# A change to a kernel

A Trainium2 kernel in raw Bass. Each change is traced through the code before it is run; then its result is given, and at the end why.

## The inputs

The reference program's inputs, by name, type and shape:

~~~text
x: float32 [4, 1024, 256]
ctx_2048: float32 [4, 64, 512]
L0_attn_w_qkva: float32 [256, 768]
L0_attn_gamma: float32 [256]
L0_xattn_Wq: float32 [256, 1024]
L0_xattn_Wkv: float32 [512, 2048]
L0_xattn_null_kv: float32 [2, 64]
L0_xattn_Wout: float32 [1024, 256]
L0_xattn_ln_scale: float32 [256]
L0_xattn_ln_bias: float32 [256]
L0_ffn_w_gate: float32 [1024, 256]
L0_ffn_w_up: float32 [1024, 256]
L0_ffn_w_down: float32 [256, 1024]
~~~

## The kernel

This version passes the check below. Parts that the changes do not touch are left out, as marked.

~~~python
from contextlib import ExitStack
import concourse.bass as bass
from concourse import mybir
F32 = mybir.dt.float32
F32R = mybir.dt.float32r
BF16 = mybir.dt.bfloat16
I16 = mybir.dt.int16
ALU = mybir.AluOpType
ACT = mybir.ActivationFunctionType
AX = mybir.AxisListType
P = 128
MAGIC = 12582912.0
QMAX = 127.0
CLIP = 1e-5
def decoder_layer(nc, x, ctx_in, w_qkva, gamma, Wq, Wkv, null_kv, Wout, ln_scale, ln_bias,
                  w_gate, w_up, w_down, out):
    B, N, D = x.shape
    MK, CTX = ctx_in.shape[1:]
    INNER = Wq.shape[1]
    DH = null_kv.shape[1]
    H = INNER // DH
    FI = w_gate.shape[0]
    T = B * N // P
    TB = N // P
    KD = D // P
    GT = 4
    GN = GT * P
    NG = T // GT
    HC = INNER // P
    J = MK + 1
    HB = H // 2
    CC = CTX // P
    FC = FI // P
    BM = B * MK
# ... lines 35 to 37 left out
    with ExitStack() as stack:
        def sbuf(name, shape, dt=F32):
            return stack.enter_context(nc.sbuf_tensor(name, shape, dt))
        def sem(name):
            return stack.enter_context(nc.semaphore(name))
        psum = stack.enter_context(nc.psum_tensor("psum", [P, 8, 512], F32))
        def bank(b, n=512):
            return psum[:, b, 0:n]
        def banks(b, n):
            return psum[:, b:b + n, :]
        xs = sbuf("xs", [P, T, D])
        VW = sbuf("VW", [P, B, HC, D])
        NR = P
# ... lines 51 to 93 left out
        with ExitStack() as early:
            region_w = early.enter_context(nc.sbuf_tensor("region_w", [P, KD * B * H * MK], F32))
            region_a = early.enter_context(nc.sbuf_tensor("region_a", [P, GT * D + 4 * KD * GN], F32))
            w1hi = early.enter_context(nc.sbuf_tensor("w1hi", [P, KD, 3 * D], F32R))
            w1lo = early.enter_context(nc.sbuf_tensor("w1lo", [P, KD, 3 * D], F32R))
            xT1hi = early.enter_context(nc.sbuf_tensor("xT1hi", [P, 2, KD, GN], F32R))
            xT1lo = early.enter_context(nc.sbuf_tensor("xT1lo", [P, 2, KD, GN], F32R))
            region_b = early.enter_context(nc.sbuf_tensor("region_b", [P, 2048 + 9216], F32))
# ... lines 102 to 107 left out
        def carve(region, spec):
            views, at = {}, 0
            for name, n in spec:
                views[name] = region[:, at:at + n]
                at += n
            assert at <= region.shape[1], (at, region.shape)
            return views
        GD = GT * D
# ... lines 116 to 141 left out
        COPIED = 5
        WHOLE_Y = 2
        WHOLE = 4
        def slot_of(h):
            return h - h % 4 + 2 * (h % 2) + (h % 4) // 2
# ... lines 147 to 151 left out
        WN = FI * D // P
# ... lines 153 to 182 left out
        FFN_LOADS = (16 * KD, 16 * KD, 16 * FC)
# ... lines 184 to 204 left out
        yT_copied = sem("yT_copied")
        y_split = sem("y_split")
        y_plane_T = [sem(f"y_plane_T{i}") for i in range(2)]
        y_merged = sem("y_merged")
        x1_done = sem("x1_done")
        st2_done = sem("st2_done")
        mv2_done = sem("mv2_done")
        ve2_done = sem("ve2_done")
        rstd2_done = sem("rstd2_done")
        nmr2_done = sem("nmr2_done")
        ctxT_psum = sem("ctxT_psum")
        ctxT_ready = sem("ctxT_ready")
# ... lines 217 to 303 left out
        def positive(value):
            return not isinstance(value, int) or value > 0
        def registers(eng, *values):
            return [value if isinstance(value, int) else eng.to_reg(value) for value in values]
        def exists(n, count):
            return not isinstance(n, int) or 0 <= n < count
        def upto(n, count):
            return min(n, count) if isinstance(n, int) else n
        def filling(n):
            return isinstance(n, int) and 0 <= n < 5
        late_pairs = VW[:, :, HC // 2:, :].rearrange("p b c n -> p b (c n)")
        wsum = VW[:, B - 1, HC - 1, :]
        def e_of(t):
            return late_pairs[:, 2 * t:2 * t + 2, 0:HB * J] if t < 2 else \
                e2[:, t % 2, :].rearrange("p (r n) -> p r n", r=2)
        def p_of(t):
            return p2[:, 1 - t % 2, :]
        def score_bank(t):
            return 6 if t < 2 else 0
        def gate_bank(n):
            return 4 if n < T - 2 else 0
        def nh_of(t):
            return nh_end if t >= T - 6 and t % 2 == 0 else nh3
        def y_plane(u, plane):
            return a["y"][:, u * KD * GN:(u + 1) * KD * GN].bitcast(I16).rearrange("p (n s) -> p n s", s=2)[:, :, plane]
        def rows_of_y(g):
            return f["kvT"] if g < NG - 2 else a["xn"] if g < NG - 1 else f["ctx"]
        def merged_plane(g, plane):
            return rows_of_y(g).bitcast(I16).rearrange("p (t k d s) -> p k t d s", t=GT, k=KD, s=2)[:, :, :, :, plane]
        def turned_plane(plane):
            return y_planes_T[:, plane, :, :].rearrange("p (k t) d -> p k t d", k=KD)
        def half(n):
            return n >> 1
        def batch(n):
            b = n >> (TB.bit_length() - 1)
            return b if isinstance(b, int) else b.with_bounds(min_val=0, max_val=B - 1)
        def groups(step):
            for g in range(-2, NG + 2):
                step(g, g % 2)
        def steps(step):
            for n in range(T):
                step(n, n % 4)
        block = stack.enter_context(nc.Block())
        @block.sync
        def _(sp):
            def load_by_columns(i, w):
                for k in range(w.shape[1] // P):
                    at = k * w.shape[0]
                    sp.dma_start(raw[i][:, at:at + w.shape[0]].rearrange("p (o c) -> p o c", c=P),
                                 w[:, k * P:(k + 1) * P].rearrange("(o p) c -> p o c", p=P)).then_inc(ffn_loaded[i], 16)
            def weight_T(i, wT):
                sp.wait_ge(tern_ready, i + 1)
                sp.dma_start_transpose(wT[:, :, :].rearrange("p k (o c) -> p (k o) c", c=P), tern[i]).then_inc(wT_ready[i], 16)
# ... lines 357 to 385 left out
            def transpose_y(g):
                for plane in range(2):
                    sp.wait_ge(y_split, 2 * (g - WHOLE_Y) + plane + 1)
                    if g > WHOLE_Y:
                        sp.wait_ge(y_merged, 2 * (g - WHOLE_Y))
                    sp.dma_start_transpose(y_planes_T[:, plane, :, :], y_planes[:, plane, :]) \
                        .then_inc(y_plane_T[plane], 16)
            for g in range(WHOLE_Y, NG - 1):
                transpose_y(g)
# ... lines 395 to 401 left out
            def transpose_h(t):
                sp.wait_ge(nh_ready, t + 1)
                if t > 1:
                    sp.wait_ge(down_psum, t - 1)
                sp.dma_start_transpose(nhT3[t % 2], nh_of(t)).then_inc(nhT_ready[t % 2], 16)
            def transpose_z(t):
                sp.wait_ge(n3_ready, t + 1)
                if t > 1:
                    sp.wait_ge(up_psum, t - 1)
                sp.dma_start_transpose(nT3[:, t % 2, :, :], n3[:, t % 2, :]).then_inc(nT_ready[t % 2], 16)
            def store(t):
                sp.wait_ge(x3_done, t + 1)
                sp.dma_start(out_t[:, t, :], xs[:, t, :]).then_inc(stored, 16)
            def stages2_3(n, u4):
                if n == T - 1:
                    transpose_z(n - 3)
                if exists(n - 6, T):
                    transpose_h(n - 6)
                if n < T - 1 and exists(n - 3, T):
                    transpose_z(n - 3)
                if n < T - 1 and exists(n - 7, T):
                    store(n - 7)
# ... lines 424 to 442 left out
        def _(pool):
            pool.memset(expo[:, 0:GT], -0.5).then_inc(consts_set, 1)
            pool.memset(expo[:, GT:2 * GT], 0.5).then_inc(consts_set, 1)
            pool.memset(ident[:, :], 0.0).then_inc(ident_set, 1)
            pool.memset(ident16[:, :], 0.0).then_inc(ident_set, 1)
            pool.wait_ge(ident_set, 2)
            for t in (ident, ident16):
                pool.affine_select(out=t[:, :], in_=t[:, :], compare_op=ALU.not_equal, fill=1.0, base=0,
                                   pattern=[[-1, P]], channel_multiplier=1).then_inc(ident_set, 1)
            pool.memset(ones[:, :], 1.0).then_inc(consts_set, 1)
            pool.memset(ones_r[:, :].bitcast(F32), 1.0).then_inc(consts_set, 1)
            pool.memset(nvsel[:, :], 0.0).then_inc(nvsel_zero, 1)
            pool.wait_ge(consts_set, 2)
            def rounded(i):
                pool.wait_ge(wrecip_done, 1)
                pool.tensor_scalar(raw[i], raw[i], wrecip[:, (2, 3, 0)[i]:(2, 3, 0)[i] + 1], MAGIC, ALU.mult, ALU.add) \
                    .then_inc(magic_added, 1)
                pool.wait_ge(magic_added, i + 1)
                pool.tensor_scalar(raw[i], raw[i], 1.0, -MAGIC, ALU.mult, ALU.add).then_inc(round_done, 1)
            def split_context():
                pool.wait_ge(q_psum, NG)
                pool.wait_ge(ctxT_ready, 1)
                pool.tensor_copy(ctxThi, ctxT).then_inc(ctxT_hi_ready, 1)
                pool.wait_ge(ctxT_hi_ready, 1)
                pool.tensor_tensor(ctxTlo, ctxT, ctxThi.bitcast(F32), ALU.subtract).then_inc(ctxT_lo_ready, 1)
            def split_kvw(i):
                w = (wk if i < HC else wv)[:, :, (i % HC) * P:(i % HC + 1) * P]
                pool.wait_ge(wk_loaded if i < HC else wv_loaded, 16)
                if i > WHOLE + 1:
                    pool.wait_ge(fT_psum, i - 1)
                pool.tensor_copy(kvwhi[:, i % 2, :, :], w).then_inc(kvw_hi, 1)
                pool.wait_ge(kvw_hi, i - WHOLE + 1)
                pool.tensor_tensor(kvwlo[:, i % 2, :, :], w, kvwhi[:, i % 2, :, :].bitcast(F32), ALU.subtract) \
                    .then_inc(kvw_ready, 1)
            def deviation2(g):
                pool.wait_ge(ve2_done, g + 1)
                pool.tensor_tensor(rstd2[:, g * GT:(g + 1) * GT], ve2[:, :], expo[:, 0:GT], ALU.pow).then_inc(rstd2_done, 1)
            def stage1(g, u):
                if exists(g + 2, NG):
                    pool.wait_ge(pw_in_set, 2 * (g + 2) + 2)
                    pool.tensor_tensor(pw_out[:, :], pw_in[:, :], expo[:, :], ALU.pow).then_inc(pw_done, 1)
                if g == NG:
                    split_context()
                if exists(g - 2, NG - 1):
                    deviation2(g - 2)
                if exists(g - 1, WHOLE_Y):
                    pool.wait_ge(yT_copied, g)
                    rows = xs[:, (g - 1) * GT:g * GT, :]
                    pool.tensor_tensor(rows, rows, yTs, ALU.add).then_inc(x1_done, 1)
                elif exists(g - 1, COPIED):
                    for plane in range(2):
                        pool.wait_ge(y_plane_T[plane], 16 * (g - WHOLE_Y))
                        pool.tensor_copy(merged_plane(g - 1, plane), turned_plane(plane)).then_inc(y_merged, 1)
                    pool.wait_ge(y_merged, 2 * (g - WHOLE_Y))
                    rows = xs[:, (g - 1) * GT:g * GT, :]
                    pool.tensor_tensor(rows, rows, yTs, ALU.add).then_inc(x1_done, 1)
                if isinstance(g, int) and g == NG - 2:
                    pool.wait_ge(null_loaded, 64)
                    pool.tensor_scalar(nulls_neg[:, :], nulls[:, :], -1.0, 0.0, ALU.mult, ALU.add) \
                        .then_inc(nulls_negated, 1)
                    rounded(0)
                    rounded(1)
                if isinstance(g, int) and g == NG - 1:
                    rounded(2)
            groups(stage1)
            split_kvw(WHOLE)
            split_kvw(WHOLE + 1)
            for i in range(WHOLE + 2, HC + 5):
                split_kvw(i)
                if i == HC + 2:
                    deviation2(NG - 1)
            pool.wait_ge(nvsel_zero, 1)
            for row in (0, DH // 2):
                pool.tensor_copy(nvsel[:, row:row + 1], nulls[:, 1:2]).then_inc(nv_set, 1)
            pool.wait_ge(wout_loaded, 16)
            pool.tensor_tensor(wsum, wout[:, 0, :], wout[:, 1, :], ALU.add).then_inc(wout_summed, 1)
            for pair in range(2, HC):
                pool.wait_ge(wout_summed, pair - 1)
                pool.tensor_tensor(wsum, wsum, wout[:, pair, :], ALU.add).then_inc(wout_summed, 1)
            split_kvw(HC + 5)
            def add_output(t):
                v = t % 2
                pool.wait_ge(y2_ready, t + 1)
                pool.tensor_tensor(y2[:, v, :], y2[:, v, :], ls_bc[:, :], ALU.mult).then_inc(y2_scaled, 1)
                pool.wait_ge(y2_scaled, t + 1)
                pool.tensor_tensor(y2[:, v, :], y2[:, v, :], lb_bc[:, :], ALU.add).then_inc(y2_biased, 1)
                pool.wait_ge(y2_biased, t + 1)
                pool.tensor_tensor(xs[:, t, :], xs[:, t, :], y2[:, v, :], ALU.add).then_inc(x2_done, 1)
            def probabilities(t):
                v = t % 2
                pool.wait_ge(rden_done, t + 1)
                if t > 1:
                    pool.wait_ge(pT1_psum, t - 1)
                if t < 2:
                    if t == 1:
                        pool.wait_ge(kvw_ready, 2 * HC - WHOLE)
                    for hh in range(2):
                        heads = slice(hh * HB, (hh + 1) * HB)
                        pool.tensor_tensor(p_of(t).rearrange("p (h j) -> p h j", j=MK)[:, heads, :],
                                           e_of(t)[:, hh, :].rearrange("p (h j) -> p h j", j=J)[:, :, 0:MK],
                                           rden[:, v, heads].unsqueeze(2).broadcast_to([P, HB, MK]), ALU.mult) \
                            .then_inc(*((p_ready, 1) if hh == 1 else (p_first, 1)))
                else:
                    e = e2[:, v, :].rearrange("p (h j) -> p h j", j=J)
                    pool.tensor_tensor(p_of(t).rearrange("p (h j) -> p h j", j=MK), e[:, :, 0:MK],
                                       rden[:, v, :].unsqueeze(2).broadcast_to([P, H, MK]), ALU.mult) \
                        .then_inc(p_ready, 1)
            def cast_h(t):
                pool.wait_ge(hq_done, t + 1)
                if t == T - 6:
                    pool.wait_ge(xT2_psum, T // 2)
                elif t > T - 6:
                    pool.wait_ge(nhT_ready[t % 2], 16 * (t // 2))
                elif t > 0:
                    pool.wait_ge(nhT_ready[(t - 1) % 2], 16 * ((t - 1) // 2 + 1))
                pool.tensor_copy(nh_of(t), nq3).then_inc(nh_ready, 1)
            def deviation4(t):
                u = t % 2
                pool.wait_ge(mv4_done, t + 1)
                if t > 1:
                    pool.wait_ge(z_ready, t - 1)
                pool.tensor_scalar(sc4[:, u, 0:1], mv4[:, u, 1:2], 1e-5, None, ALU.add).then_inc(ve4_done, 1)
                pool.wait_ge(ve4_done, t + 1)
                pool.tensor_tensor(sc4[:, u, 1:2], sc4[:, u, 0:1], expo[:, 0:1], ALU.pow).then_inc(rstd4_done, 1)
                pool.wait_ge(rstd4_done, t + 1)
                pool.tensor_scalar(sc4[:, u, 2:3], mv4[:, u, 0:1], sc4[:, u, 1:2], -1.0, ALU.mult, ALU.mult) \
                    .then_inc(nmr4_done, 1)
            def deviation3(t):
                u = t % 2
                pool.wait_ge(mv3_done, t + 1)
                pool.tensor_scalar(sc3[:, u, 0:1], mv3[:, u, 1:2], 1e-6, None, ALU.add).then_inc(ve3_done, 1)
                pool.wait_ge(ve3_done, t + 1)
                pool.tensor_tensor(sc3[:, u, 1:2], sc3[:, u, 0:1], expo[:, 0:1], ALU.pow).then_inc(rstd3_done, 1)
                pool.wait_ge(rstd3_done, t + 1)
                pool.tensor_scalar(sc3[:, u, 2:3], mv3[:, u, 0:1], sc3[:, u, 1:2], -1.0, ALU.mult, ALU.mult) \
                    .then_inc(nmr3_done, 1)
            def quantise_z(t):
                v = t % 2
                pool.wait_ge(qr_done, t + 1)
                pool.tensor_scalar(z3[:, v, :], z3[:, v, :], qr[:, v, 1:2], MAGIC, ALU.mult, ALU.add) \
                    .then_inc(zq_done, 1)
                pool.wait_ge(zq_done, t + 1)
                if t > 1:
                    pool.wait_ge(nT_ready[v], 16 * (t // 2))
                pool.tensor_scalar(n3[:, v, :], z3[:, v, :], 1.0, -MAGIC, ALU.mult, ALU.add).then_inc(n3_ready, 1)
            def stages2_3(n, u4):
                if exists(n - 1, T):
                    add_output(n - 1)
                if n > 0 and exists(n + 1, T):
                    probabilities(n + 1)
                if n == T - 1:
                    deviation4(n - 2)
                    quantise_z(n - 3)
                if exists(n - 6, T):
                    cast_h(n - 6)
                if n < T - 1:
                    if exists(n, T):
                        deviation3(n)
                    if exists(n - 2, T):
                        deviation4(n - 2)
                    if exists(n - 3, T):
                        quantise_z(n - 3)
            probabilities(0)
            split_kvw(2 * HC - 2)
            split_kvw(2 * HC - 1)
            probabilities(1)
            pool.wait_ge(ln_loaded, 32)
            steps(stages2_3)
            deviation4(T - 2)
            quantise_z(T - 3)
            deviation3(T - 1)
            cast_h(T - 6)
            add_output(T - 1)
            quantise_z(T - 2)
            deviation4(T - 1)
            cast_h(T - 5)
            quantise_z(T - 1)
            for t in range(T - 4, T - 1):
                cast_h(t)
        @block.scalar
        def _(act):
            act.preload_act_table(ACT.Sigmoid)
            def absum_of(i):
                act.wait_ge(ffn_loaded[i], FFN_LOADS[i])
                act.activation(tern[i], raw[i], ACT.Abs, accum_out=absum[:, i:i + 1]).then_inc(absum_done, 1)
            def merge_y(g, planes=(0, 1)):
                for plane in planes:
                    act.wait_ge(y_plane_T[plane], 16 * (g - WHOLE_Y + 1))
                    if plane == 0:
                        act.wait_ge(x1_done, g)
                    act.activation(merged_plane(g, plane), turned_plane(plane), ACT.Copy).then_inc(y_merged, 1)
            def stage1(g, u):
                v = 1 - u
                if exists(g - 1, NG) and g - 1 >= WHOLE_Y:
                    act.wait_ge(y1_done, g)
                    for plane in range(2):
                        if g - 1 > WHOLE_Y:
                            act.wait_ge(y_plane_T[plane], 16 * (g - 1 - WHOLE_Y))
                        act.activation(y_planes[:, plane, :], y_plane(v, plane), ACT.Copy).then_inc(y_split, 1)
                if exists(g - 1, WHOLE_Y):
                    act.wait_ge(yT_psum, g)
                    if positive(g - 1):
                        act.wait_ge(x1_done, g - 1)
                    act.activation(yTs, banks(6, 2).rearrange("p b (t d) -> p (b t) d", d=D), ACT.Copy) \
                        .then_inc(yT_copied, 1)
                if exists(g, NG):
                    act.wait_ge(a_psum, g + 1)
                    if positive(2 * g):
                        act.wait_ge(hid_done, 2 * g)
                    if positive(g - 1):
# ... lines 653 to 679 left out
            def put_kvT(i):
                act.wait_ge(fT_psum, i + 1)
                if positive(i - 3):
                    act.wait_ge(fold_psum, i - 3 if i - 4 < HC else HC + (i - 4 - HC) // 2 + 1)
                null = 0 if i < HC else 1
                act.activation(kvT[:, i % 4, :], bank(i % 2, BM), ACT.Identity, bias=nulls_neg[:, null:null + 1]) \
                    .then_inc(kvT_ready, 1)
# ... lines 687 to 703 left out
            def put_values_second(q):
                if q == 0:
                    act.wait_ge(wT_ready[2], 16)
                if q == 2:
                    act.wait_ge(p_ready, 2)
                act.wait_ge(fold_psum, HC + q + 1)
                for half_ in range(2):
                    act.activation(VW[:, 2:4, 2 * q + half_, :], bank(3 + 2 * half_).rearrange("p (b n) -> p b n", b=2),
                                   ACT.Copy).then_inc(vw_second, 1)
            def norm2(n, slot):
                act.activation(xn2[:, slot, :], xs[:, n, :], ACT.Identity, bias=nmr2[:, bass.ds(n, 1)],
                               scale=rstd2[:, bass.ds(n, 1)]).then_inc(xn2_ready, 1)
            def norm2_pair(q, r):
                if positive(q - 1):
                    act.wait_ge(xT2_psum, q - 1)
                norm2(2 * q, 2 * r)
                norm2(2 * q + 1, 2 * r + 1)
            def xT2_pair(q, r):
                act.wait_ge(xT2_psum, q + 1)
                if positive(4 * q - 4):
                    act.wait_ge(sim_psum, 4 * q - 4)
                act.activation(xT2hi[:, r, :, :], bank(6).rearrange("p (k n) -> p k n", k=KD), ACT.Copy) \
                    .then_inc(xT2_ready, 1)
            def norm_out(n, v):
                act.wait_ge(nmr3_done, n)
                if positive(n - 2):
                    act.wait_ge(x2_done, n - 2)
                act.activation(y2[:, v, :], bank(7, D), ACT.Identity, bias=sc3[:, v, 2:3],
                               scale=sc3[:, v, 1:2]).then_inc(y2_ready, 1)
# ... lines 733 to 741 left out
            def quantise_h(t):
                if t < T - 6:
                    act.wait_ge(qr_done, t + 3)
                else:
                    act.wait_ge(qrh_done, t - (T - 6) + 1)
                if t > 0:
                    act.wait_ge(nh_ready, t)
                act.wait_ge(h_ready, t + 1)
                act.activation(nq3, hid3[t % 2], ACT.Copy, scale=qr[:, t % 2, 0:1]).then_inc(hq_done, 1)
            def norm3(n, v):
                act.wait_ge(nmr4_done, n - 2)
                if positive(n - 4):
                    act.wait_ge(n3_ready, n - 4)
                act.activation(z3[:, v, :], xs[:, n - 3, :], ACT.Identity, bias=sc4[:, v, 2:3],
                               scale=sc4[:, v, 1:2]).then_inc(z_ready, 1)
            for i in range(HC):
                put_kvT(i + 1)
                if i == HC - 1:
                    xT2_pair(0, 0)
                put_keys_hi(i)
                if i in (1, 2):
                    merge_y(NG - 1, (i - 1,))
                if i == 5:
                    act.wait_ge(nmr2_done, 1)
                    act.wait_ge(x1_done, NG)
                    norm2_pair(0, 0)
            def exponential(t):
                act.wait_ge(shift_done, t + 1)
                act.wait_ge(sim_sub, 2 * t + 2)
                e = e_of(t) if t < 2 else e2[:, t % 2, :]
                act.activation(e, e, ACT.Exp, scale=-1.0).then_inc(exp_done, 1)
            put_kvT(HC + 1)
            put_kvT(HC + 2)
            act.preload_act_table(ACT.Exp)
            norm2_pair(1, 1)
            exponential(0)
            put_values_second(0)
            put_kvT(HC + 3)
            put_kvT(HC + 4)
            put_values_second(1)
            put_kvT(HC + 5)
            exponential(1)
            put_kvT(HC + 6)
            put_kvT(HC + 7)
            put_values_second(2)
            xT2_pair(1, 1)
            act.wait_ge(vnull_psum, 1)
            act.activation(vnull[:, :], psum[0:NR, 7, 0:D], ACT.Copy).then_inc(vnull_hi, 1)
            act.wait_ge(nmr2_done, NG)
            norm2(4, 0)
            put_values_second(3)
            def stages2_3(n, u4):
                u, v = u4 % 2, 1 - u4 % 2
                even = u4 % 2 == 0 and exists(n, T - 4)
                if n == T - 2:
                    act.preload_act_table(ACT.Silu)
                if n == T - 1:
                    silu_gate(n, v)
                if exists(n - 1, T):
                    norm_out(n, v)
                if exists(n, T):
                    act.wait_ge(pT0_psum, n + 1)
                    if positive(n):
                        act.wait_ge(out_psum, n)
                    act.activation(pT[:, 0:HC // 2, :], bank(4).rearrange("p (c n) -> p c n", n=P), ACT.Copy) \
                        .then_inc(pT0_ready, 1)
                    act.wait_ge(pT1_psum, n + 1)
                    act.activation(pT[:, HC // 2:HC, :], bank(5).rearrange("p (c n) -> p c n", n=P), ACT.Copy) \
                        .then_inc(pT1_ready, 1)
                if exists(n - 5, T) and n < T - 1:
                    silu_gate(n, v)
                if exists(n - 6, T):
                    quantise_h(n - 6)
                if exists(n - 3, T):
                    norm3(n, v)
                if exists(n, T - 5):
                    act.wait_ge(xT2_psum, (n + 1) // 2 + 1)
                    norm2(n + 5, (n + 5) % 4)
                if even:
                    xT2_pair(half(n) + 2, u4 // 2)
                if exists(n + 2, T):
                    exponential(n + 2)
            steps(stages2_3)
            norm3(T, (T - 3) % 2)
            silu_gate(T, (T - 5) % 2)
            norm3(T + 1, (T - 2) % 2)
            quantise_h(T - 6)
            silu_gate(T + 1, (T - 4) % 2)
            norm_out(T, (T - 1) % 2)
            quantise_h(T - 5)
            silu_gate(T + 2, (T - 3) % 2)
            norm3(T + 2, (T - 1) % 2)
            quantise_h(T - 4)
            silu_gate(T + 3, (T - 2) % 2)
            quantise_h(T - 3)
            silu_gate(T + 4, (T - 1) % 2)
            quantise_h(T - 2)
            act.wait_ge(last_psum, 1)
            act.wait_ge(down_psum, T - 2)
            act.activation(nhT3[(T - 1) % 2][:, 0:FC // 2, :].rearrange("p k n -> p (k n)"),
                           bank(4).bitcast(BF16)[:, 0:FI // 2], ACT.Copy).then_inc(last_T, 1)
        @block.vector
        def _(dve):
            def ternary(i):
                dve.wait_ge(round_done, i + 1)
                dve.tensor_scalar(tern[i], raw[i], 1.0, -1.0, ALU.min, ALU.max).then_inc(tern_ready, 1)
            def stats2(g):
                dve.wait_ge(x1_done, g + 1)
                for t in range(GT):
                    dve.bn_stats(st2[:, t, :], xs[:, g * GT + t, :]).then_inc(st2_done, 1)
                for t in range(GT):
                    dve.wait_ge(st2_done, GT * g + t + 1)
                    dve.bn_aggr(mv2[:, t, :], st2[:, t, :]).then_inc(mv2_done, 1)
                dve.wait_ge(mv2_done, GT * (g + 1))
                dve.tensor_scalar(ve2[:, :], mv2[:, :, 1], 1e-5, None, ALU.add).then_inc(ve2_done, 1)
            def shift2(g):
                dve.wait_ge(rstd2_done, g + 1)
                dve.scalar_tensor_tensor(out=nmr2[:, g * GT:(g + 1) * GT], in0=mv2[:, :, 0], scalar=-1.0,
                                         in1=rstd2[:, g * GT:(g + 1) * GT], op0=ALU.mult, op1=ALU.mult) \
                    .then_inc(nmr2_done, 1)
            def add_y(g):
                rows = xs[:, g * GT:(g + 1) * GT, :]
                dve.wait_ge(y_merged, 2 * (g + 1 - WHOLE_Y))
                dve.tensor_tensor(rows, rows, rows_of_y(g).rearrange("p (t d) -> p t d", t=GT), ALU.add) \
                    .then_inc(x1_done, 1)
            def query_weights():
                dve.wait_ge(wqT_psum, 2)
                dve.tensor_scalar(wqT[:, HC // 2:HC, :].rearrange("p c n -> p (c n)"),
                                  banks(4, 2).rearrange("p b n -> p (b n)"), DH ** -0.5, None, ALU.mult) \
                    .then_inc(wqT1_ready, 1)
            def xT1_lesser(g, slot):
                dve.wait_ge(xT1_hi, g + 1)
                dve.tensor_tensor(xT1lo[:, slot, :, :], banks(0, 2), xT1hi[:, slot, :, :].bitcast(F32),
                                  ALU.subtract).then_inc(xT1_ready, 1)
            def stage1(g, u):
                v = 1 - u
                if exists(g + 2, NG):
                    dve.wait_ge(x_loaded[min(g + 2, 3) if isinstance(g, int) else 3], 16)
                    for t in range(GT):
                        dve.bn_stats(st1[:, t, :], xs[:, (g + 2) * GT + t, :]).then_inc(st1_done, 1)
                    for t in range(GT):
                        count, = registers(dve, GT * (g + 2) + t + 1)
                        dve.wait_ge(consts_set, 2)
                        dve.wait_ge(st1_done, count)
                        dve.bn_aggr(mv1[:, t, :], st1[:, t, :]).then_inc(mv1_done, 1)
                    dve.wait_ge(mv1_done, GT * (g + 3))
                    dve.tensor_scalar(pw_in[:, 0:GT], mv1[:, :, 1], 1e-5, None, ALU.add).then_inc(pw_in_set, 1)
                    dve.tensor_scalar(pw_in[:, GT:2 * GT], mv1[:, :, 1], 0.0, None, ALU.max) \
                        .then_inc(pw_in_set, 1)
                if isinstance(g, int) and g == -1:
                    xT1_lesser(g + 1, v)
                if g == NG:
                    query_weights()
                if exists(g - 2, NG - 1) and g - 2 >= COPIED:
                    add_y(g - 2)
                if exists(g - 2, NG - 1):
                    stats2(g - 2)
                if exists(g + 2, NG):
                    dve.wait_ge(pw_done, g + 3)
                    dve.scalar_tensor_tensor(out=nrm[:, 0, :], in0=pw_out[:, 0:GT], scalar=D ** 0.5,
                                             in1=pw_out[:, GT:2 * GT], op0=ALU.mult, op1=ALU.mult) \
                        .then_inc(nrm_done, 1)
                    dve.wait_ge(nrm_done, 3 * (g + 2) + 1)
                    dve.tensor_scalar(nrm[:, 1, :], nrm[:, 0, :], 1e-12, None, ALU.max).then_inc(nrm_done, 1)
                    dve.wait_ge(nrm_done, 3 * (g + 2) + 2)
                    dve.reciprocal(nrm[:, 2, :], nrm[:, 1, :]).then_inc(nrm_done, 1)
                    dve.wait_ge(nrm_done, 3 * (g + 2) + 3)
                    if positive(GT * (g + 1)):
                        dve.wait_ge(xn1_done, GT * (g + 1))
                    dve.scalar_tensor_tensor(out=r1[:, u, :], in0=pw_out[:, 0:GT], scalar=D ** 0.5,
                                             in1=nrm[:, 2, :], op0=ALU.mult, op1=ALU.mult) \
                        .then_inc(r1_done, 1)
                    dve.wait_ge(r1_done, g + 3)
                    dve.scalar_tensor_tensor(out=nmr1[:, u, :], in0=mv1[:, :, 0], scalar=-1.0, in1=r1[:, u, :],
                                             op0=ALU.mult, op1=ALU.mult).then_inc(nmr1_done, 1)
                if isinstance(g, int) and g == -2:
                    for k in range(KD):
                        dve.wait_ge(w1_hi, k + 1)
                        dve.scalar_tensor_tensor(out=w1lo[:, k, :], in0=w1[:, k, :], scalar=gcol[:, k:k + 1],
                                                 in1=w1hi[:, k, :].bitcast(F32), op0=ALU.mult,
                                                 op1=ALU.subtract).then_inc(w1_split, 1)
                if isinstance(g, int) and g == NG - 1:
                    ternary(0)
                if isinstance(g, int) and g == NG:
                    ternary(2)
                if exists(g, NG):
                    dve.wait_ge(sig_ready, g + 1)
                    dve.wait_ge(kv_psum, g + 1)
                    if u == 1:
                        dve.wait_ge(hid_done, 2 * g)
                    for k in range(KD):
                        dve.tensor_tensor_scan(out=hid[:, u, k, :], data0=hid[:, u, k, :], data1=bank(4 + k),
                                               initial=hid[:, v, k, GN - 1:GN] if u == 1 else 0.0,
                                               op0=ALU.mult, op1=ALU.add).then_inc(hid_done, 1)
                if exists(g + 1, NG) and not (isinstance(g, int) and g == -1):
                    xT1_lesser(g + 1, v)
                if exists(g, NG):
                    dve.wait_ge(q_psum, g + 1)
                    dve.wait_ge(hid_done, 2 * g + 2)
                    if positive(g - 1) and g - 2 < WHOLE_Y:
                        dve.wait_ge(yT_psum, g - 1)
                    elif positive(g - 1):
                        dve.wait_ge(y_split, 2 * (g - 1 - WHOLE_Y))
                    dve.tensor_tensor(y1[:, u, :, :], banks(2, 2), hid[:, u, :, :], ALU.mult) \
                        .then_inc(y1_done, 1)
                if isinstance(g, int) and g == NG - 1:
                    ternary(1)
                if exists(g - 2, NG - 1):
                    shift2(g - 2)
                if g == 5:
                    dve.wait_ge(tot_psum, 1)
                    dve.tensor_scalar(wscale[:, 2:4], bank(6, 2), 1.0 / (FI * D), CLIP, ALU.mult, ALU.max) \
                        .then_inc(wscale_done, 1)
                    dve.tensor_scalar(wscale[:, 0:2], psum[:, 6, 2:3].broadcast_to([P, 2]), 1.0 / (FI * D), CLIP,
                                      ALU.mult, ALU.max).then_inc(wscale_done, 1)
                    dve.wait_ge(wscale_done, 2)
                    dve.reciprocal(wrecip[:, :], wscale[:, :]).then_inc(wrecip_done, 1)
            groups(stage1)
            def put_keys_lo(i):
                for half_ in range(2):
                    at = slot_of(2 * i + half_) * MK
                    dve.wait_ge(m_hi, 2 * i + half_ + 1)
                    dve.tensor_tensor(Mlo[:, :, :, at:at + MK],
                                      bank(2 + 2 * (i % 2) + half_).rearrange("p (k b j) -> p k b j", k=KD, b=B),
                                      Mhi[:, :, :, at:at + MK].bitcast(F32), ALU.subtract).then_inc(m_lo, 1)
            def put_values_first(q):
                if q == 0:
                    dve.wait_ge(wT_ready[2], 16)
                if q == 2:
                    dve.wait_ge(p_ready, 1)
                dve.wait_ge(fold_psum, HC + q + 1)
                for half_ in range(2):
                    dve.tensor_copy(VW[:, 0:2, 2 * q + half_, :], bank(2 + 2 * half_).rearrange("p (b n) -> p b n", b=2)) \
                        .then_inc(vw_first, 1)
            def xT2_lesser(q, r):
                dve.wait_ge(xT2_ready, q + 1)
                dve.tensor_tensor(xT2lo[:, r, :, :], bank(6).rearrange("p (k n) -> p k n", k=KD), xT2hi[:, r, :, :].bitcast(F32),
                                  ALU.subtract).then_inc(xT2_lo_ready, 1)
            for i in range(HC):
                if i == HC - 1:
                    xT2_lesser(0, 0)
                put_keys_lo(i)
                if i == 3:
                    add_y(NG - 1)
                if i == 4:
                    stats2(NG - 1)
                if i == HC - 1:
                    shift2(NG - 1)
            def softmax_half(n, hh, u):
                scores = bank(score_bank(n) + hh).rearrange("p (h j) -> p h j", j=MK)
                e = e_of(n)[:, hh, :].rearrange("p (h j) -> p h j", j=J)
                dve.wait_ge(sim_psum, 2 * n + hh + 1)
                if hh == 0:
                    if positive(n):
                        dve.wait_ge(shift_done, n)
                    if positive(n - 1):
                        dve.wait_ge(p_ready, n - 1)
                dve.tensor_reduce(mx[:, hh, :], scores, AX.X, ALU.max).then_inc(max_done, 1)
                dve.wait_ge(max_done, 2 * n + hh + 1)
                if hh == 1:
                    null = e_of(n).rearrange("p r (h j) -> p r h j", j=J)[:, :, :, MK]
                    dve.tensor_scalar(null, mx[:, :, :], 0.0, None, ALU.max).then_inc(shift_done, 1)
                dve.scalar_tensor_tensor(out=e[:, :, 0:MK], in0=mx[:, hh, :].unsqueeze(2).broadcast_to([P, HB, MK]),
                                         scalar=0.0, in1=scores, op0=ALU.max, op1=ALU.subtract).then_inc(sim_sub, 1)
            def exp_sum(n, slot):
                dve.wait_ge(exp_done, n + 1)
                if n < 2:
                    dve.tensor_reduce(den[:, :].rearrange("p (r h) -> p r h", r=2),
                                      e_of(n).rearrange("p r (h j) -> p r h j", j=J), AX.X, ALU.add).then_inc(den_done, 1)
                else:
                    dve.tensor_reduce(den[:, :], e2[:, slot, :].rearrange("p (h j) -> p h j", j=J), AX.X, ALU.add) \
                        .then_inc(den_done, 1)
            def exp_sum_reciprocal(n, slot):
                dve.wait_ge(den_done, n + 1)
                dve.reciprocal(rden[:, slot, :], den[:, :]).then_inc(rden_done, 1)
            for t in range(2):
                softmax_half(t, 0, t)
                softmax_half(t, 1, t)
                if t == 0:
                    put_values_first(0)
                exp_sum(t, t)
                exp_sum_reciprocal(t, t)
                if t == 0:
                    put_values_first(1)
            put_values_first(2)
            xT2_lesser(1, 1)
            dve.wait_ge(vnull_hi, 1)
            row = slice(DH // 2, DH // 2 + 1)
            dve.tensor_tensor(vnull[row, :], psum[row, 7, 0:D], vnull[row, :].bitcast(F32), ALU.subtract) \
                .then_inc(vnull_ready, 1)
            put_values_first(3)
            def hidden_layer(n, v):
                dve.wait_ge(up_psum, n - 4)
                dve.wait_ge(zw_done, n - 4)
                dve.wait_ge(silu_ready, n - 4)
                dve.scalar_tensor_tensor(out=hid3[v], in0=banks(2, 2).rearrange("p b n -> p (b n)"),
                                         scalar=hzw[:, (n - 5) % 4, 3:4], in1=hid3[v], op0=ALU.mult, op1=ALU.mult) \
                    .then_inc(h_ready, 1)
            def hidden_max(n, v):
                dve.wait_ge(h_ready, n - 4)
                dve.tensor_reduce(amax[:, v, 0:1], hid3[v], AX.X, ALU.max, apply_absolute_value=True) \
                    .then_inc(hmax_done, 1)
            def hidden_weight(t, v):
                dve.tensor_scalar(hzw[:, (t + 2) % 4, 0:1], qs[:, v, 0:1], wscale[:, 0:1], None, ALU.mult) \
                    .then_inc(hw_done, 1)
            def stats4(t):
                dve.wait_ge(x2_done, t + 1)
                if t > 1:
                    dve.wait_ge(nmr4_done, t - 1)
                dve.bn_stats(st4[:, t % 2, :], xs[:, t, :]).then_inc(st4_done, 1)
            def mean4(t):
                dve.wait_ge(st4_done, t + 1)
                dve.bn_aggr(mv4[:, t % 2, :], st4[:, t % 2, :]).then_inc(mv4_done, 1)
            def z_max(t):
                dve.wait_ge(z_ready, t + 1)
                dve.tensor_reduce(amax[:, t % 2, 1:2], z3[:, t % 2, :], AX.X, ALU.max, apply_absolute_value=True) \
                    .then_inc(zmax_done, 1)
            def scales(t, hidden_too):
                v = t % 2
                both = slice(0 if hidden_too else 1, 2)
                dve.wait_ge(zmax_done, t + 1)
                if hidden_too:
                    dve.wait_ge(hmax_done, t - 1)
                dve.tensor_scalar(qs[:, v, both], amax[:, v, both], CLIP, 1.0 / QMAX, ALU.max, ALU.mult) \
                    .then_inc(qs_done, 1)
                dve.wait_ge(qs_done, t + 1)
                dve.reciprocal(qr[:, v, both], qs[:, v, both]).then_inc(qr_done, 1)
                if hidden_too:
                    dve.tensor_tensor(hzw[:, t % 4, :].rearrange("p (r c) -> p r c", r=2),
                                      wscale[:, :].rearrange("p (r c) -> p r c", r=2),
                                      qs[:, v, :].unsqueeze(2).broadcast_to([P, 2, 2]), ALU.mult).then_inc(zw_done, 1)
                else:
                    dve.tensor_scalar(hzw[:, t % 4, 2:4], wscale[:, 2:4], qs[:, v, 1:2], None, ALU.mult) \
                        .then_inc(zw_done, 1)
            def scale_h(t):
# ... lines 1077 to 1092 left out
            def stages2_3(n, u4):
                u, v = u4 % 2, 1 - u4 % 2
                head = isinstance(n, int) and n < 5
                if exists(n + 2, T):
                    softmax_half(n + 2, 0, u)
                if head and n > 0:
                    exp_sum(n + 1, v)
                    exp_sum_reciprocal(n + 1, v)
                if exists(n + 2, T) and not filling(n):
                    softmax_half(n + 2, 1, u)
                if filling(n):
                    softmax_half(n + 2, 1, u)
                if u == 1 and exists(n, T - 3):
                    xT2_lesser(half(n) + 2, u4 // 2)
                if not head and exists(n + 1, T):
                    exp_sum(n + 1, v)
                if exists(n - 2, T):
                    stats4(n - 2)
                if not head and exists(n + 1, T):
                    exp_sum_reciprocal(n + 1, v)
                if exists(n - 2, T):
                    mean4(n - 2)
                if exists(n - 5, T):
                    hidden_layer(n, v)
                if n == T - 1:
                    z_max(n - 3)
                    scales(n - 3, False)
                if exists(n - 5, T):
                    hidden_max(n, v)
                if exists(n, T):
                    dve.wait_ge(out_psum, n + 1)
                    dve.bn_stats(st3[:, :], bank(7, D)).then_inc(st3_done, 1)
                    dve.wait_ge(st3_done, n + 1)
                    dve.bn_aggr(mv3[:, u, :], st3[:, :]).then_inc(mv3_done, 1)
                if n < T - 1:
                    if exists(n - 3, T):
                        z_max(n - 3)
                        scales(n - 3, exists(n - 5, T))
                    if exists(n - 7, T):
                        residual(n - 7)
            steps(stages2_3)
            def last_values(t):
                hidden_layer(t + 5, t % 2)
            def last_max(t):
                hidden_max(t + 5, t % 2)
# ... lines 1138 to 1182 left out
        def _(pe):
            def group(dst, terms):
                for i, (lhsT, rhs) in enumerate(terms):
                    mm = pe.matmul(dst, lhsT, rhs, start=i == 0, stop=i == len(terms) - 1)
                return mm
            pe.wait_ge(ident_set, 4)
            pe.wait_ge(consts_set, 4)
            def kv_T(i):
                if positive(i - 1):
                    pe.wait_ge(kvT_ready, i - 1)
                if i < WHOLE:
                    pe.wait_ge(ctxT_ready, 1)
                    pe.wait_ge(wk_loaded, 16)
# ... lines 1196 to 1198 left out
                pe.wait_ge(ctxT_lo_ready, 1)
                pe.wait_ge(kvw_hi, i - WHOLE + 1)
                for j, (w, c_) in enumerate(((kvwhi, ctxThi), (kvwhi, ctxTlo), (kvwlo, ctxThi))):
                    if j == 2:
                        pe.wait_ge(kvw_ready, i - WHOLE + 1)
                    for k in range(CC):
                        mm = pe.matmul(bank(i % 2, BM), w[:, i % 2, k, :], c_[:, k, :], start=j == 0 and k == 0,
# ... lines 1206 to 1268 left out
            def wq_T(part):
                for c_ in range(part * HC // 2, (part + 1) * HC // 2):
                    for k in range(KD):
                        mm = pe.transpose(psum[:, 2 + c_ // 2, (c_ % 2) * D + k * P:(c_ % 2) * D + (k + 1) * P],
                                          wq_raw[:, k, c_ * P:(c_ + 1) * P], ident[:, :])
                mm.then_inc(wqT_psum, 1)
# ... lines 1275 to 1305 left out
            def null_values():
                pe.wait_ge(nv_set, 2)
                pe.wait_ge(wout_summed, HC - 1)
                pe.matmul(psum[0:NR, 7, 0:D], nvsel[:, :], wsum, start=True, stop=True).then_inc(vnull_psum, 1)
# ... lines 1310 to 1368 left out
                def up():
                    if positive(n - 5):
                        pe.wait_ge(h_ready, n - 5)
                    for j in range(2):
                        mm = group(bank(2 + j), [(nT3[:, slot, k, :], wuT[:, k, j * 512:(j + 1) * 512]) for k in range(KD)])
                    mm.then_inc(up_psum, 1)
# ... lines 1375 to 1390 left out
            def stages2_3(n, u4):
                u, v = u4 % 2, 1 - u4 % 2
                if exists(n + 2, T):
                    scores_half(n + 2, 0, (u4 + 2) % 4, half(n + 2 - u), batch(n + 2))
                    if not filling(n):
                        scores_half(n + 2, 1, (u4 + 2) % 4, half(n + 2 - u), batch(n + 2))
                else:
                    gate_up(n, v)
                if exists(n, T):
                    if n == 0:
                        pe.wait_ge(vw_first, HC)
                        pe.wait_ge(vw_second, HC)
                    pe.wait_ge(p_ready, n + 1)
                    if positive(n):
                        pe.wait_ge(pT0_ready, n)
                    if positive(n - 5):
                        pe.wait_ge(silu_ready, min(n - 5, T - 7))
                    for i in range(HC // 2):
                        mm = pe.transpose(psum[:, 4, i * P:(i + 1) * P], p_of(n)[:, i * P:(i + 1) * P], ident[:, :])
                    mm.then_inc(pT0_psum, 1)
                    if positive(n):
                        pe.wait_ge(pT1_ready, n)
                    if positive(n - 7):
                        pe.wait_ge(x3_done, n - 7)
                    for i in range(HC // 2):
                        at = (HC // 2 + i) * P
                        mm = pe.transpose(psum[:, 5, i * P:(i + 1) * P], p_of(n)[:, at:at + P], ident[:, :])
                    mm.then_inc(pT1_psum, 1)
                if filling(n):
                    scores_half(n + 2, 1, (u4 + 2) % 4, half(n + 2 - u), batch(n + 2))
                if exists(n + 2, T) and exists(n - 5, T):
                    gate_up(n, v)
                if exists(n, T):
                    if positive(n):
                        pe.wait_ge(y2_ready, n)
                    if n == 0:
                        pe.wait_ge(vnull_ready, 1)
                    pe.matmul(bank(7, D), ones_r[:, :], vnull[:, :], start=True, stop=False)
                    pe.wait_ge(pT0_ready, n + 1)
                    for pair in range(HC // 2):
                        pe.matmul(bank(7, D), pT[:, pair, :], VW[:, batch(n), pair, :], start=False, stop=False)
                if exists(n, T):
                    pe.wait_ge(pT1_ready, n + 1)
                    for pair in range(HC // 2, HC):
                        mm = pe.matmul(bank(7, D), pT[:, pair, :], VW[:, batch(n), pair, :], start=False,
                                       stop=pair == HC - 1)
                    mm.then_inc(out_psum, 1)
                if u == 0 and exists(n, T - 4):
                    pair_T(half(n) + 2, u4 // 2)
                if exists(n - 7, T):
                    down(n - 7, n)
# ... lines 1442 to 1462 left out
_INS = ['x', 'ctx_2048', 'L0_attn_w_qkva', 'L0_attn_gamma', 'L0_xattn_Wq', 'L0_xattn_Wkv', 'L0_xattn_null_kv',
        'L0_xattn_Wout', 'L0_xattn_ln_scale', 'L0_xattn_ln_bias', 'L0_ffn_w_gate', 'L0_ffn_w_up', 'L0_ffn_w_down']
def kernel(**inputs):
# ... lines 1466 to 1471 left out
    for name in _INS:
        a = _np.ascontiguousarray(inputs[name])
        arrays[f"in_{name}_dram"] = a
        args.append(nc.dram_tensor(f"in_{name}_dram", a.shape, _mybir.dt.from_np(a.dtype), kind="ExternalInput").ap())
    shape = arrays["in_x_dram"].shape
    args.append(nc.dram_tensor("out_dram", shape, _mybir.dt.float32, kind="ExternalOutput").ap())
# ... lines 1478 to 1481 left out
~~~

## The check

Each version is built for the chip and then run in the instruction-level simulator with its race detector on. The run must end, and the outputs must be finite and agree with the reference within bounds. A version can fail by a data race, a semaphore race, a deadlock, NaN or inf, wrong values, a read of memory that it has not written, or a refusal by the build. The simulator fills memory that was never written with NaN and refuses most reads of bytes that still belong to an earlier tile.

## Change 1, to the kernel above

~~~diff
--- before.py
+++ after.py
@@ -483,8 +483,8 @@
                     pool.tensor_tensor(pw_out[:, :], pw_in[:, :], expo[:, :], ALU.pow).then_inc(pw_done, 1)
                 if g == NG:
                     split_context()
-                if exists(g - 2, NG - 1):
-                    deviation2(g - 2)
+                if g == NG or g == NG + 1:
+                    deviation2(g - NG)
                 if exists(g - 1, WHOLE_Y):
                     pool.wait_ge(yT_copied, g)
                     rows = xs[:, (g - 1) * GT:g * GT, :]
@@ -505,12 +505,10 @@
                 if isinstance(g, int) and g == NG - 1:
                     rounded(2)
             groups(stage1)
-            split_kvw(WHOLE)
-            split_kvw(WHOLE + 1)
-            for i in range(WHOLE + 2, HC + 5):
+            for i in range(WHOLE, HC + 5):
                 split_kvw(i)
-                if i == HC + 2:
-                    deviation2(NG - 1)
+                if i in (5, 7, 9, 11):
+                    deviation2((i - 1) // 2)
             pool.wait_ge(nvsel_zero, 1)
             for row in (0, DH // 2):
                 pool.tensor_copy(nvsel[:, row:row + 1], nulls[:, 1:2]).then_inc(nv_set, 1)
@@ -519,6 +517,7 @@
             for pair in range(2, HC):
                 pool.wait_ge(wout_summed, pair - 1)
                 pool.tensor_tensor(wsum, wsum, wout[:, pair, :], ALU.add).then_inc(wout_summed, 1)
+            deviation2(6)
             split_kvw(HC + 5)
             def add_output(t):
                 v = t % 2
@@ -606,6 +605,7 @@
             split_kvw(2 * HC - 2)
             split_kvw(2 * HC - 1)
             probabilities(1)
+            deviation2(7)
             pool.wait_ge(ln_loaded, 32)
             steps(stages2_3)
             deviation4(T - 2)
@@ -787,7 +787,7 @@
             xT2_pair(1, 1)
             act.wait_ge(vnull_psum, 1)
             act.activation(vnull[:, :], psum[0:NR, 7, 0:D], ACT.Copy).then_inc(vnull_hi, 1)
-            act.wait_ge(nmr2_done, NG)
+            act.wait_ge(nmr2_done, 6)
             norm2(4, 0)
             put_values_second(3)
             def stages2_3(n, u4):
@@ -814,6 +814,8 @@
                     quantise_h(n - 6)
                 if exists(n - 3, T):
                     norm3(n, v)
+                if n == 8:
+                    act.wait_ge(nmr2_done, NG)
                 if exists(n, T - 5):
                     act.wait_ge(xT2_psum, (n + 1) // 2 + 1)
                     norm2(n + 5, (n + 5) % 4)
@@ -894,8 +896,11 @@
                     query_weights()
                 if exists(g - 2, NG - 1) and g - 2 >= COPIED:
                     add_y(g - 2)
-                if exists(g - 2, NG - 1):
-                    stats2(g - 2)
+                if g == NG - 1:
+                    stats2(0)
+                if g == NG:
+                    shift2(0)
+                    stats2(1)
                 if exists(g + 2, NG):
                     dve.wait_ge(pw_done, g + 3)
                     dve.scalar_tensor_tensor(out=nrm[:, 0, :], in0=pw_out[:, 0:GT], scalar=D ** 0.5,
@@ -946,8 +951,6 @@
                         .then_inc(y1_done, 1)
                 if isinstance(g, int) and g == NG - 1:
                     ternary(1)
-                if exists(g - 2, NG - 1):
-                    shift2(g - 2)
                 if g == 5:
                     dve.wait_ge(tot_psum, 1)
                     dve.tensor_scalar(wscale[:, 2:4], bank(6, 2), 1.0 / (FI * D), CLIP, ALU.mult, ALU.max) \
@@ -981,12 +984,24 @@
                 if i == HC - 1:
                     xT2_lesser(0, 0)
                 put_keys_lo(i)
+                if i == 0:
+                    shift2(1)
+                    stats2(2)
+                if i == 1:
+                    shift2(2)
+                if i == 2:
+                    stats2(3)
                 if i == 3:
+                    shift2(3)
                     add_y(NG - 1)
                 if i == 4:
-                    stats2(NG - 1)
-                if i == HC - 1:
-                    shift2(NG - 1)
+                    stats2(4)
+                if i == 5:
+                    shift2(4)
+                if i == 6:
+                    stats2(5)
+                if i == 7:
+                    shift2(5)
             def softmax_half(n, hh, u):
                 scores = bank(score_bank(n) + hh).rearrange("p (h j) -> p h j", j=MK)
                 e = e_of(n)[:, hh, :].rearrange("p (h j) -> p h j", j=J)
@@ -1023,13 +1038,17 @@
                 exp_sum_reciprocal(t, t)
                 if t == 0:
                     put_values_first(1)
+                    stats2(6)
+            shift2(6)
             put_values_first(2)
             xT2_lesser(1, 1)
+            stats2(7)
             dve.wait_ge(vnull_hi, 1)
             row = slice(DH // 2, DH // 2 + 1)
             dve.tensor_tensor(vnull[row, :], psum[row, 7, 0:D], vnull[row, :].bitcast(F32), ALU.subtract) \
                 .then_inc(vnull_ready, 1)
             put_values_first(3)
+            shift2(7)
             def hidden_layer(n, v):
                 dve.wait_ge(up_psum, n - 4)
                 dve.wait_ge(zw_done, n - 4)
~~~

### Trace

1. The diff, hunk by hunk.
- Pool `stage1`: `deviation2(g - 2)` for g=2..8 becomes `deviation2(0)` at g=NG and `deviation2(1)` at g=NG+1. It touches `ve2`, `rstd2`, `ve2_done` and `rstd2_done`.
- Pool `split_kvw` loop: now starts at `WHOLE`, with `deviation2` at i=5,7,9,11.
- Pool: `deviation2(6)` goes before `split_kvw(HC + 5)`, and `deviation2(7)` after `probabilities(1)`.
- ACT: the wait before `norm2(4, 0)` drops from NG to 6, and a wait for NG is added at n == 8.
- DVE `stage1`: `stats2(0)` at NG-1; `shift2(0)` and `stats2(1)` at NG; the old per-group calls go.
- DVE keys loop: stats/shift of groups 1 to 5 are spread over i=0..7.
- DVE afterwards: `stats2(6)` at t=0, then `shift2(6)`, `stats2(7)`, `shift2(7)`.

2. Sizes. `deviation2(7)` replaces `deviation2(NG - 1)`, and the four `put_values` calls fill `2 * q + half_`, so NG=8, T=32, GT=4, HC=8. `groups` runs g=-2..9.

3. Is each group done once and in order? Pool order is 0 (g=8), 1 (g=9), 2,3,4,5 (i=5,7,9,11), 6, 7: (i-1)//2 gives 2,3,4,5. DVE stats order is 0,1,2,3,4,5,6,7, and shift order is the same. Every cumulative count (`GT * g + t + 1`, `g + 1`) matches this order.

4. `ve2` and `mv2` are single buffers. Can stats2(g+1) overwrite them early? DVE has shift2(0) before stats2(1), shift2(1) before stats2(2), shift2(2) at i=1 before stats2(3) at i=2, shift2(3) at i=3 before stats2(4), shift2(4) at i=5 before stats2(5), shift2(5) at i=7 before stats2(6), and shift2(6) before stats2(7). Each shift waits `rstd2_done, g + 1`, so Pool has read `ve2`. The shift's own read of `mv2` precedes the next `bn_aggr`, which waits on `st2_done` from a `bn_stats` issued after that shift. The Vector queue is strict FIFO in the Trainium skill's PSUM page. Closed.

5. `x1_done` has increments from Pool (rows 0..4) and DVE (5..7). The removed stats2(4) had waited for 5 before `add_y(5)`. Can `add_y(5)` now increment ahead of Pool's fifth? It waits `y_merged` ≥ 8. Pool supplies 6 over groups 2..4, and the last two come from `merge_y(5)`, whose plane 0 does `act.wait_ge(x1_done, g)` with 5. The same holds for group 6, with `y_merged` ≥ 10 behind `x1_done` ≥ 6. The call sites for 5 and 6 are in left-out ACT lines, but the counts need them. stats2(0..7) therefore find their rows written: groups 0..6 by DVE g=8, and group 7 by `add_y(7)` at i=3.

6. Waits lost on Pool. Formerly Pool passed `ve2_done` ≥ 7 at g=8, which put `add_y(6)` before its `split_kvw` writes. Now deviation2(1) waits `ve2_done` ≥ 2, set by stats2(1), which follows `add_y(6)` at DVE g=8. The same point is reached before `split_kvw(4)`. `split_context()` sits ahead of the wait in both forms and keeps `q_psum` and `ctxT_ready`.

7. ACT readers. i=5 waits `nmr2_done` ≥ 1: group 0 covers `norm2` of 0..3. `norm2(4, 0)` needs group 1, and has 6. Stages n=0..7 read n+5 = 5..12, groups 1..3, covered. n=8 waits 8 before `norm2(13)`; n=26 reads row 31, covered. `nmr2_done` implies `rstd2` through shift2's wait. The wait for 6 also reaches DVE i=7, the place that shift2(7) used to mark.

8. Cycles, start. DVE g=8: shift2(0) needs Pool's deviation2(0), which needs `ve2_done` 1 (DVE g=7) and `split_context`. `query_weights` precedes the shift, so its banks are freed. `ternary(2)` now follows shift2(0), but already-queued Pool `rounded(2)` at g=7 feeds it, and Pool does not wait on it. No cycle in printed lines.

9. Cycles, keys loop. i=1: shift2(2) needs Pool i=5, whose splits 4 and 5 have no `fT_psum` wait; deviation2(2) needs stats2(2) at DVE i=0. i=3: shift2(3) needs splits 6 and 7, thus `fT_psum` 6, i.e. kv_T(5), which needs `kvT_ready` 4, from `put_kvT(3)` at ACT i=2. i=5: shift2(4) needs split 9, kv_T(7), `kvT_ready` 6, from ACT i=4. i=7: shift2(5) needs split 11, `fT_psum` 10, kv_T(9), `kvT_ready` 8, from `put_kvT(7)` at ACT i=6. At each block DVE has already done `put_keys_lo(i)`, so earlier key banks are released.

10. Cycle through deviation2(6)? It waits `ve2_done` 7, from stats2(6), placed after `put_values_first(1)`, which needs `fold_psum` ≥ 10. That fold uses kvT rows 10 and 11, splits up to 11; Pool has issued splits through 12. `split_kvw(13)` now stands behind deviation2(6). If TensorE issued kv_T(13) before value fold 1, the circle would close. The value-fold issue order is in left-out TensorE lines. Printed ACT order is `put_kvT(12)`, `put_values_second(1)`, `put_kvT(13)`, so ACT does not demand kv_T(13) first. `exp_sum(0)` needs `exponential(0)`, which follows only `put_kvT(10)`. The printed lines leave no cycle, but this remains the weakest point.

11. Cycle through group 7? stats2(7) follows `xT2_lesser(1, 1)`, which needs ACT after `put_values_second(2)`, hence `p_ready` 2, hence `probabilities(1)`. That is ahead of deviation2(7) on Pool. `probabilities(1)` needs `rden_done` 2, ahead of shift2(6). `exponential(1)` needs `put_kvT(13)`, hence split 13, hence deviation2(6), hence stats2(6) at t=0: all earlier. shift2(7) then needs deviation2(7) only, and ACT needs it first at n=8.

12. Later writers of `xs`: `add_output(28)` follows norm2 of row 28, which sits behind `nmr2_done` 8, so stats2(7) has finished. Operands, shapes and space are unchanged. Allocation lines for `st2`, `mv2` and `ve2` are left out; no printed line shows sharing.

13. Weighing. Counts, single buffers, row reads and both producers of `x1_done` close. The riskiest access is the new `ve2` write by stats2(6) with Pool blocked at deviation2(6) ahead of split 13; shift2(5)'s `rstd2_done` wait closes the overwrite, and the printed ACT order is compatible with progress. The forecast is a pass, with deadlock as the alternative.

Verdict before the run: it passes the check (chance of passing: 69 in 100).

### Result

The version failed with a data race.

~~~text
RaceCondition: Single-core race (core 0)
WRITE(region_b) without proper synchronization with prior op READ(region_b) which is Pool instruction #21, but this WRITE is only synchronized with Pool instructions through #20.
Prior Instruction I-402 :  PL TensorTensor wait:S[yT_copied]>=2 out=[dt.float32@xs_set+1024:[[8192, 128], [1, 1024]]] in=[dt.float32@xs_set+1024:[[8192, 128], [1, 1024]], dt.float32@region_b_set+10240:[[11264, 128], [1, 1024]]] op=AluOpType.add  update:S[x1_done]++1
Current Instruction I-406 :  PL TensorCopy wait:S[y_plane_T0]>=16 out=[dt.int16@region_b_set+20480:[[22528, 128], [256, 2], [512, 4], [2, 128]]] in=[dt.int16@region_b_set+6144:[[22528, 128], [1, 1024]]]  update:S[y_merged]++1
~~~

## Trying a fix

The message sets Pool's `TensorCopy` I-406, a write of `region_b`, against Pool's own earlier read in I-402, Pool instruction #21; the write is synchronized only through #20. I-402 waits `yT_copied` >= 2, so it is the `yTs` add of group 1 at g=2. I-406 waits `y_plane_T0` >= 16, so it is the plane 0 copy at g=3. Int16 offset 20480 is float offset 10240, so `merged_plane(2, 0)` overwrites the bytes being read. Formerly `deviation2(1)` came first at g=3: its `ve2_done` >= 2 came from `stats2(1)`, which had waited `x1_done` >= 2. Replacing `deviation2(g - 2)` in Pool's `stage1` removed that link. A repair must order each first copy after the previous add. A direct `x1_done` wait in the copied branch does so for g=3, 4 and 5 and leaves the new statistics schedule intact.

~~~diff
--- before.py
+++ after.py
@@ -491,4 +491,5 @@
                     pool.tensor_tensor(rows, rows, yTs, ALU.add).then_inc(x1_done, 1)
                 elif exists(g - 1, COPIED):
+                    pool.wait_ge(x1_done, g - 1)
                     for plane in range(2):
                         pool.wait_ge(y_plane_T[plane], 16 * (g - WHOLE_Y))
~~~

At g=3, 4 and 5 the wait asks for 2, 3 and 4 increments of `x1_done`, all from adds that Pool has already issued, so it closes the overwrite without a cycle. Both planes follow it. No count or allocation changes. The remaining risk is a hidden fault: another lost link in left-out lines, or a deadlock at `deviation2(6)` ahead of split 13 if TensorE wants that split before value fold 1. The printed orders favour a pass moderately. Chance of passing: 70 in 100.

The patched version passed the check.

The pass confirms that the direct `x1_done` wait cures the missing order in trips 3 to 5, and that no deadlock at `deviation2(6)` appears; the patched version was not run on a chip. No part of the moved schedule is given up. Each first copy now waits for the previous add, so Pool may not overlap those two instructions. The same wait could stand right after each add.

## Why change 1 failed

The rule comes from the message: an earlier instruction of Pool counts as ordered before a later one only through a wait or an explicit drain, even when it merely read the bytes. Before the change, the wait chain inside `deviation2(g - 2)` supplied that order in each trip of the copied branch.

On a chip, harm is not expected (not run). Both instructions cover 128 partitions from the same start, so each Q7 core overwrites only what it read itself. The Trainium skill's GPSIMD page says a core starts its next instruction after finishing its share, and names the hazard for partitions a different core wrote. There the page and the checker differ, so the added wait mainly satisfies the checker.

The trace in hindsight. Step 6 went wrong. Headed "Waits lost on Pool", it examined only "Formerly Pool passed `ve2_done` ≥ 7 at g=8". It took the removed `deviation2(g - 2)` to matter only at the end of stage 1, and did not run trips 3 to 5, where the same call had stood just ahead of the merge branch.

Running g=3 would have shown it: `rows_of_y(2)` is `f["kvT"]`, and the add after the merge reads `yTs` as the merged rows, so the two names must share bytes. No remaining Pool wait covers the previous trip's read of them. Step 5 counted `x1_done` for its consumers in `stats2` and `merge_y`, not as the release of `yTs`. Step 4 covered `ve2` and `mv2` but not this buffer.

The counts of step 3, the single-buffer order of step 4 and the row counts of step 7 hold. The deadlock feared in step 10 did not occur: the patched version keeps that placement of `deviation2(6)` and ends.

To carry over. When a call with a wait inside is moved out of a loop, run every trip it leaves and ask which reused buffer its wait chain released, including one that an earlier instruction of the same engine read: this checker wants a wait or an explicit drain between two Pool instructions when one of them writes bytes that the other reads or writes.
